# Gated expert layer, cross-attention and top-2 routed experts over token tiles

A Trainium2 kernel in raw Bass, and a series of changes to it. Each change is traced through the code, then its result is given.

The kernel keeps the 32 token tiles in `X`, prepares the attention matrices in a first phase, applies a layer of nine gated experts to every tile in `layer0`, and then runs `attention`, `router` and routed `experts` for two groups of 16 tiles. Each engine has its own instruction stream: the Tensor engine multiplies and transposes into eight PSUM banks, the Scalar and Vector engines evacuate them, and the DMA queues move weights and rows. In `experts` the 40 slot tiles per group pass through four `xs` buffers and two each of `xT`, `hs`, `hT` and `ys`, which are views of the one tensor `B`. Named semaphores order consumers behind producers and the reuse of a buffer behind its readers, and `meet` is a barrier between phases.

## The inputs

The reference program's inputs, by name, type and shape:

~~~text
x: float32 [4, 1024, 256]
ctx_1024: float32 [4, 64, 256]
L0_xattn_conv_w: float32 [4, 256, 256]
L0_xattn_conv_b: float32 [256]
L0_ffn_routing_W: float32 [8, 256]
L0_ffn_expert_bias: float32 [8]
L0_ffn_sW1: float32 [256, 128]
L0_ffn_sb1: float32 [128]
L0_ffn_sW2: float32 [128, 256]
L0_ffn_sb2: float32 [256]
L0_ffn_rW1: float32 [8, 256, 128]
L0_ffn_rb1: float32 [8, 128]
L0_ffn_rW2: float32 [8, 128, 256]
L0_ffn_rb2: float32 [8, 256]
L1_xattn_Wq: float32 [256, 1024]
L1_xattn_bq: float32 [1024]
L1_xattn_Wk: float32 [256, 1024]
L1_xattn_bk: float32 [1024]
L1_xattn_Wv: float32 [256, 1024]
L1_xattn_bv: float32 [1024]
L1_xattn_Wo: float32 [1024, 256]
L1_xattn_bo: float32 [256]
L1_ffn_Wr: float32 [256, 8]
L1_ffn_W1: float32 [8, 256, 384]
L1_ffn_W2: float32 [8, 384, 256]
L1_ffn_W3: float32 [8, 256, 384]
~~~

## The kernel

This version passes the check below. Parts that the changes do not touch are left out, as marked.

~~~python
from contextlib import ExitStack
import numpy as np
import concourse.bass as bass
from concourse import mybir
F32 = mybir.dt.float32
F32R = mybir.dt.float32r
BF16 = mybir.dt.bfloat16
I32 = mybir.dt.int32
ALU = mybir.AluOpType
ACT = mybir.ActivationFunctionType
AX = mybir.AxisListType
P = 128
NB, T, D = 4, 1024, 256
DC = D // P
S = 64
TILES = NB * T // P
GROUPS = 2
GT = TILES // GROUPS
BT = T // P
E = 8
E9 = E + 1
H0, H1 = 128, 384
QT = 4
QN = QT * P
QUADS = TILES // QT
UNITS = QUADS * E9
HC1 = H1 // P
XW = 260
SLOT_TILES = 2 * GT + E
NHEAD, DH = 16, 64
PAIRS = NHEAD // 2
HK = NHEAD * S
CONV = 512
RATE = 4
EPS = 1e-5
SMALL = 13
MAGIC = 1597463007.0
def build(nc, x, ctx_in, conv_w, conv_b, rout_w, rout_b, sw1, sb1, sw2, sb2, rw1, rb1, rw2, rb2,
          wq, bq, wk, bk, wv, bv, wo, bo, wr, w1, w2, w3, out):
    st = ExitStack()
    with st:
        st.enter_context(nc.allow_non_contiguous_dma(reason="bias columns and router weights, small"))
        def sb(name, shape, dt=F32, stack=st):
            return stack.enter_context(nc.sbuf_tensor(name, shape, dt))
        def sem(name):
            return st.enter_context(nc.semaphore(name))
        X = sb("X", [P, TILES, D])
        crow = sb("crow", [65, HK])
        zero4 = sb("zero4", [P, XW])
        def carve(mem, at, n, pattern=None, **k):
            v = mem[:, at:at + n]
            return v.rearrange(pattern, **k) if pattern else v
        ident = sb("ident", [P, P])
        ones = sb("ones", [P, P])
# ... lines 55 to 66 left out
        L = sb("L", [P, TILES, E])
        oh1, oh2, wk1, wk2 = (sb(n, [P, TILES, E]) for n in ("oh1", "oh2", "wk1", "wk2"))
        m1, m2, hot = (sb(n, [P, TILES]) for n in ("m1", "m2", "hot"))
        M = sb("M", [P, E, GT], BF16)
        segm = sb("segm", [P, E * GT])
        thr = sb("thr", [P, GT])
        slotno = sb("slotno", [P, SLOT_TILES])
        te, ti, ones8 = (sb(n, [P, E]) for n in ("te", "ti", "ones8"))
        wt = [sb(f"wt{k}", [P, GROUPS, GT]) for k in range(2)]
        slot = [sb(f"slot{k}", [P, GROUPS, GT], I32) for k in range(2)]
        eid_f = sb("eid_f", [P, SLOT_TILES])
        eid = sb("eid", [P, GROUPS, SLOT_TILES], I32)
        mx = sb("mx", [P, NHEAD])
        sm = sb("sm", [P, NHEAD])
# ... lines 81 to 83 left out
        C = sb("C", [S, D], stack=s1)[:, :]
# ... lines 85 to 88 left out
                              for n in ("kbd", "vbd", "ast", "vst"))
        convw_sb = sb("convw_sb", [P, RATE, DC, D], stack=s1)[:, :, :, :]
        ctxT = sb("ctxT", [P, DC, NB * S], stack=s1)[:, :, :]
        CT = sb("CT", [P, 2, D], stack=s1)[:, :, :]
        U = sb("U", [P, 2, D], stack=s1)[:, :, :]
        UT = sb("UT", [P, DC, NB * S], stack=s1)[:, :, :]
        s1.close()
        s2 = ExitStack()
        stage = sb("stage", [P, DC * E9 * H0 + E9 * D], stack=s2)
        w1_raw = stage[:, 0:DC * E9 * H0].rearrange("p (c e h) -> p c e h", c=DC, e=E9)
        w2_raw = stage[:, DC * E9 * H0:].rearrange("p (e n) -> p e n", e=E9)
        cfT = stage[0:2 * E9, 0:TILES * P].rearrange("p (q n) -> p q n", q=QUADS)
        b2_raw = sb("b2_raw", [2 * E9, D], stack=s2)
        w1h, w1l = (sb(n, [P, DC, E9, H0], F32R, s2) for n in ("w1h", "w1l"))
        w2h, w2l = (sb(n, [P, E9, D], F32R, s2) for n in ("w2h", "w2l"))
        b2h, b2l = (sb(n, [2 * E9, D], F32R, s2) for n in ("b2h", "b2l"))
        roh, rol = (sb(n, [P, DC, E], F32R, s2) for n in ("roh", "rol"))
        sel = sb("sel", [2 * E9, E9, P], F32R, s2)
        cf = sb("cf", [P, TILES, 2 * E9], F32R, s2)
        cfq = [sb(f"cfq{k}", [2 * E9, QN], F32R, s2) for k in range(2)]
        xh, xl = (sb(n, [P, QUADS, DC, QN], F32R, s2) for n in ("xh", "xl"))
        xnq = [sb(f"xnq{k}", [P, QT, D], stack=s2) for k in range(2)]
        hsl = [sb(f"hsl{k}", [P, QN], stack=s2) for k in range(2)]
        hg = [sb(f"hg{k}", [P, QN], stack=s2) for k in range(2)]
        hh = [sb(f"hh{k}", [P, QN], F32R, s2) for k in range(2)]
        hl = [sb(f"hl{k}", [P, QN], F32R, s2) for k in range(2)]
        s2.close()
        N = sb("N", [P, TILES, XW])
        w13_sb = sb("w13_sb", [P, DC, E, 2 * H1])
        w2_sb = sb("w2_sb", [P, HC1, E, D])
        A_sb = [sb(f"A{k}", [P, DC, HK])[:, :, :] for k in range(2)]
        VW_sb = [sb(f"VW{k}", [P, PAIRS, D])[:, :, :] for k in range(2)]
        B = sb("B", [P, 4608])
        pr = [carve(B, 1024 * k, 1024) for k in range(2)]
        prT = carve(B, 2048, 1024)
        xn_a = [carve(B, 3072 + 256 * k, 256) for k in range(2)]
        xnT_a = [carve(B, 3584 + 256 * k, 256, "p (c n) -> p c n", c=DC) for k in range(2)]
        xs = [carve(B, XW * k, XW) for k in range(4)]
        xT = [carve(B, 1040 + 256 * k, 256, "p (c n) -> p c n", c=DC) for k in range(2)]
        hs = [carve(B, 1552 + H1 * k, H1) for k in range(2)]
        hT = [carve(B, 2320 + H1 * k, H1, "p (c n) -> p c n", c=HC1) for k in range(2)]
        ys = [carve(B, 3088 + 256 * k, 256) for k in range(2)]
        wcol = carve(B, 3600, 4)
        xn4 = carve(B, 0, 1024, "p (t n) -> p t n", t=4)
        xnT4 = carve(B, 1024, 1024, "p (c n) -> p c n", c=DC)
        cmp = carve(B, 2048, SLOT_TILES * E, "p (j e) -> p j e", e=E)
        tot = carve(B, 1024, E * GT)
        inc = carve(B, 1152, E * GT)
        psum = st.enter_context(nc.psum_tensor("psum", [P, 8, 512], F32))
        bank = [psum[:, k, :] for k in range(8)]
        XS = [nc.dram_tensor(f"xs_dram{g}", [SLOT_TILES * P, XW], F32).ap() for g in range(GROUPS)]
        YS = [nc.dram_tensor(f"ys_dram{g}", [SLOT_TILES * P, D], F32).ap() for g in range(GROUPS)]
        AD = nc.dram_tensor("a_dram", [NB, P, DC, HK], F32).ap()
        VD = nc.dram_tensor("vw_dram", [NB, P, PAIRS, D], F32).ap()
        CD = nc.dram_tensor("c_dram", [NB, HK], F32).ap()
        names = """consts ctx_in u_in x_in0 x_in1 s_in0 s_in1 qk_in vo_in small_in l0_in l1_in zeroed
            u_norm ut_p ut_sb c_p c_sb s_norm c_put
            pre_t pre_ts wqt_p wqt_sb k_p k_sb v_p v_sb a_p a_sb a_out0 a_out1 c2_p c2_sb c2_out0 c2_out1 vw_p vw_sb vw_out0 vw_out1
            l_ro l_sel l_w l_b2h l_b2 l_xn l_tp l_xh l_xl l_lg l_cf l_cft l_cfa l_cfd
            l_cfq l_bc l_h l_hs l_hg l_hh l_hl l_y l_yq l_xu
            xn4_r n_cp t_p xt_a xt_d ro_p ro_sb
            spa spd r_m r_pt rout sc1 sc2
            xs_in0 xs_in1 xs_in2 xs_in3 e_tp e_xt e_h e_g e_hs e_hg e_htp e_ht e_y e_ys e_st0 e_st1
            av_in0 av_in1 a_xn a_tp a_xt a_lg a_sub a_ex a_pn a_ptp a_pta a_ptd a_o a_xu
            gat1 gat2 stored bar_pe bar_act bar_dve bar_sp""".split()
        s = {n: sem(n) for n in names}
        class Marks:
            def __init__(self, eng, own):
                self.eng, self.own, self.n = eng, own, 0
            def meet(self):
                self.n += 1
                self.eng.drain()
                self.eng.sem_inc(s[self.own], 1)
                for other in ("bar_pe", "bar_act", "bar_dve", "bar_sp"):
                    if other != self.own:
                        self.eng.wait_ge(s[other], self.n)
        block = st.enter_context(nc.Block())
        @block.sync
        def _(sp):
            meet = Marks(sp, "bar_sp").meet
            sp.dma_start(CT, ctx_in.rearrange("(q b) s d -> (b s) q d", q=2)).then_inc(s["ctx_in"], 16)
            for b in range(NB):
                sp.dma_start(U[S * (b % 2):S * (b % 2) + S, b // 2, :],
                             x[b, CONV:CONV + S, :]).then_inc(s["u_in"], 16)
            for g in range(GROUPS):
# ... lines 174 to 208 left out
            for g in range(GROUPS):
                sp.dma_start(XS[g].rearrange("(p r) d -> p r d", p=P),
                             zero4[:, :].rearrange("p (a d) -> p a d", a=1).to_broadcast([P, SLOT_TILES, XW])).then_inc(s["zeroed"], 16)
            meet()
            def experts(g):
                sp.wait_ge(s["sc1"], 16 * GT * (g + 1))
                sp.wait_ge(s["sc2"], 16 * GT * (g + 1))
                base = g * SLOT_TILES
                def load(j, b, early=False):
                    if not early:
                        sp.wait_ge(s["e_xt"], base + j - 3)
                    sp.dma_start(xs[b], XS[g][bass.ds(j * P, P), :]).then_inc(s[f"xs_in{b}"], 16)
                def store(j, b):
                    sp.wait_ge(s["e_ys"], base + j + 1)
                    sp.dma_start(YS[g][bass.ds(j * P, P), :], ys[b]).then_inc(s[f"e_st{b}"], 16)
                for j in range(4):
                    load(j, j, True)
                load(4, 0)
                load(5, 1)
                loops = (SLOT_TILES - 6) // 4
                with sp.Fori(0, loops) as h_:
                    i = h_ * 4
                    for r in range(4):
                        load(i + (r + 6), (r + 2) % 4)
                        store(i + r, r % 2)
                for j in range(4 * loops, SLOT_TILES):
                    if j + 6 < SLOT_TILES:
                        load(j + 6, (j + 6) % 4)
                    store(j, j % 2)
                for b in range(2):
                    sp.wait_ge(s[f"e_st{b}"], 8 * SLOT_TILES * (g + 1))
            for c in range(DC):
                sp.dma_start(w13_sb[:, c, :, 0:H1], w1[:, c * P:c * P + P, :].rearrange("e p h -> p e h")).then_inc(s["l1_in"], 16)
# ... lines 242 to 264 left out
        def _(po):
# ... lines 266 to 273 left out
            po.iota(thr[:, :], pattern=[[P, GT]], base=0, channel_multiplier=0,
                    allow_small_or_imprecise_dtypes=True)
            po.iota(slotno[:, :], pattern=[[1, SLOT_TILES]], base=0, channel_multiplier=0,
                    allow_small_or_imprecise_dtypes=True)
            po.memset(zero4[:, :], 0.0)
# ... lines 279 to 300 left out
            def after(n):
                for other in ("bar_pe", "bar_act", "bar_dve", "bar_sp"):
                    po.wait_ge(s[other], n)
# ... lines 304 to 314 left out
            def scatter(g):
# ... lines 316 to 318 left out
                for k in range(2):
# ... lines 320 to 322 left out
                    for t in range(GT):
                        po.indirect_dma_start(
                            XS[g], bass.IndirectOffsetOnAxis(ap=slot[k][:, g, t:t + 1], axis=0),
                            N[:, g * GT + t, :], None).then_inc(s[f"sc{k + 1}"], 16)
                    po.wait_ge(s[f"sc{k + 1}"], 16 * GT * (g + 1))
            def gather(g):
                for b in range(2):
                    po.wait_ge(s[f"e_st{b}"], 16 * (SLOT_TILES // 2) * (g + 1))
                for k in range(2):
                    for t in range(GT):
                        po.indirect_dma_start(
                            X[:, g * GT + t, :], None, YS[g],
                            bass.IndirectOffsetOnAxis(ap=slot[k][:, g, t:t + 1], axis=0),
                            compute_op=ALU.add).then_inc(s[f"gat{k + 1}"], 16)
                    po.wait_ge(s[f"gat{k + 1}"], 16 * GT * (g + 1))
# ... lines 338 to 342 left out
        def _(pe):
            meet = Marks(pe, "bar_pe").meet
            def mm(o, l, r, start, stop):
                return nc.tensor.matmul(o, l, r, start=start, stop=stop)
# ... lines 347 to 411 left out
            def layer0():
# ... lines 413 to 438 left out
                pe.wait_ge(s["l_cfa"], 1)
                pe.wait_ge(s["l_cfd"], 1)
                pe.wait_ge(s["l_w"], 2)
                pe.wait_ge(s["l_b2"], 1)
                pe.wait_ge(s["l_sel"], 1)
                def up(n, u, q, v, e, early):
# ... lines 445 to 450 left out
                    for i, (w, a) in enumerate(((w1h, xh), (w1h, xl), (w1l, xh))):
                        for c in range(DC):
                            last = nc.tensor.matmul(bank[3 + u % 2], w[:, c, e, :],
                                                    a[:, bass.ds(q, 1), c, :].rearrange("p a n -> p (a n)"),
                                                    start=i == c == 0, stop=i == 2 and c == DC - 1)
                    last.then_inc(s["l_h"], 1)
                def down(n, u, q, v, e, early):
                    pe.wait_ge(s["l_hl"], n + 1)
                    if e == 0 and not early:
                        pe.wait_ge(s["l_xu"], q - 1)
                    for t in range(QT):
# ... lines 462 to 470 left out
                def pair(h, first):
                    for u in range(2 * E9):
                        up(h * (2 * E9) + u, u, h * 2 + u // E9, u // E9, u % E9, first and u < 2)
                        w = u - 2
                        if w >= 0:
                            down(h * (2 * E9) + w, w, h * 2 + w // E9, w // E9, w % E9, first)
                        elif not first:
                            down(h * (2 * E9) + w, w + 2 * E9, h * 2 - 1, 1, w + E9, False)
                pair(0, True)
# ... lines 480 to 507 left out
            def experts(g):
                base = g * SLOT_TILES
                def xpose(j, b, b4, early=False):
                    pe.wait_ge(s[f"xs_in{b4}"], (j - b4) * 4 + 16 * (g * SLOT_TILES // 4 + 1))
                    if not early:
                        pe.wait_ge(s["e_xt"], base + j)
                    for c in range(DC):
                        last = nc.tensor.transpose(bank[0][:, c * P:c * P + P], xs[b4][:, c * P:c * P + P], ident[:, :])
                    last.then_inc(s["e_tp"], 1)
                def up(j, b, early=False):
                    ex = pe.value_load(eid[0:1, g, bass.ds(j, 1)], min_val=0, max_val=E - 1)
                    pe.wait_ge(s["e_xt"], base + j + 1)
                    if not early:
                        pe.wait_ge(s["e_hg"], base + j - 1)
                    for half, sm_name in enumerate(("e_h", "e_g")):
                        for c in range(DC):
                            last = mm(bank[2 + 2 * half + b][:, 0:H1], xT[b][:, c, :],
                                      w13_sb[:, c, bass.ds(ex, 1), half * H1:half * H1 + H1].rearrange("p a n -> p (a n)"),
                                      c == 0, c == DC - 1)
                        last.then_inc(s[sm_name], 1)
                def hpose(j, b, early=False):
                    pe.wait_ge(s["e_hg"], base + j + 1)
                    if not early:
                        pe.wait_ge(s["e_ht"], base + j - 1)
                    for c in range(HC1):
                        last = nc.tensor.transpose(bank[6 + b][:, c * P:c * P + P], hs[b][:, c * P:c * P + P], ident[:, :])
                    last.then_inc(s["e_htp"], 1)
                def down(j, b, early=False):
                    ex = pe.value_load(eid[0:1, g, bass.ds(j, 1)], min_val=0, max_val=E - 1)
                    pe.wait_ge(s["e_ht"], base + j + 1)
                    if not early:
                        pe.wait_ge(s["e_ys"], base + j)
                    for c in range(HC1):
                        last = mm(bank[1][:, 0:D], hT[b][:, c, :], w2_sb[:, c, bass.ds(ex, 1), :].rearrange("p a n -> p (a n)"),
                                  c == 0, c == HC1 - 1)
                    last.then_inc(s["e_y"], 1)
# ... lines 544 to 554 left out
                down(0, 0, True)
                with pe.Fori(0, (SLOT_TILES - 4) // 4) as h_:
                    i = h_ * 4
                    for r in range(4):
# ... lines 559 to 562 left out
                        down(i + (r + 1), b)
                z = SLOT_TILES - 1
                up(z, 1)
                hpose(z - 1, 0)
# ... lines 567 to 570 left out
            def attention(g):
                for k in range(2):
# ... lines 573 to 575 left out
                    def xpose(j, b, first):
                        pe.wait_ge(s["a_xn"], base + j + 1)
                        if not first:
                            pe.wait_ge(s["a_xt"], base + j)
                        for c in range(DC):
                            last = nc.tensor.transpose(bank[6][:, c * P:c * P + P], xn_a[b][:, c * P:c * P + P], ident[:, :])
                        last.then_inc(s["a_tp"], 1)
                    def logits(j, b, first):
                        pe.wait_ge(s["a_xt"], base + j + 1)
                        if not first:
                            pe.wait_ge(s["a_sub"], base + j - 1)
                        for h in range(2):
                            for c in range(DC):
                                mm(bank[2 * b + h], xnT_a[b][:, c, :], A_sb[k][:, c, 512 * h:512 * h + 512], c == 0, False)
                            last = mm(bank[2 * b + h], ones[32 * k:32 * k + 1, :], crow[32 * k:32 * k + 1, 512 * h:512 * h + 512], False, True)
                        last.then_inc(s["a_lg"], 1)
                    def ppose(j, b, first):
                        pe.wait_ge(s["a_pn"], base + j + 1)
                        if not first:
                            pe.wait_ge(s["a_pta"], base + j)
                            pe.wait_ge(s["a_ptd"], base + j)
                        for c in range(PAIRS):
                            last = nc.tensor.transpose(bank[4 + c // 4][:, (c % 4) * P:(c % 4) * P + P], pr[b][:, c * P:c * P + P], ident[:, :])
                        last.then_inc(s["a_ptp"], 1)
                    def values(j, b, first):
                        pe.wait_ge(s["a_pta"], base + j + 1)
                        pe.wait_ge(s["a_ptd"], base + j + 1)
                        if not first:
                            pe.wait_ge(s["a_xu"], base + j)
                        for c in range(PAIRS):
                            last = mm(bank[7][:, 0:D], prT[:, c * P:c * P + P], VW_sb[k][:, c, :], c == 0, c == PAIRS - 1)
                        last.then_inc(s["a_o"], 1)
# ... lines 608 to 643 left out
        def _(ac):
            meet = Marks(ac, "bar_act").meet
            act = nc.scalar.activation
            for dst, src in ((wk_sb, wk), (wq_sb, wq)):
                ac.dma_start(dst, src.rearrange("(c p) n -> p c n", p=P)).then_inc(s["qk_in"], 16)
# ... lines 649 to 661 left out
            ac.wait_ge(s["pre_t"], 1)
            act(ctxT, bank[0].rearrange("p (c n) -> p c n", c=DC), ACT.Copy).then_inc(s["pre_ts"], 1)
            for m in range(4):
                ac.wait_ge(s["wqt_p"], m + 1)
                act(wqT[:, 2 * m:2 * m + 2, :], bank[1 + m % 2].rearrange("p (j n) -> p j n", j=2), ACT.Copy).then_inc(s["wqt_sb"], 1)
            ac.wait_ge(s["ut_p"], 1)
            act(UT, bank[3].rearrange("p (c n) -> p c n", c=DC), ACT.Copy).then_inc(s["ut_sb"], 1)
            ac.wait_ge(s["c_p"], 1)
            act(C, bank[4][0:S, 0:D], ACT.Copy).then_inc(s["c_sb"], 1)
            ac.wait_ge(s["consts"], 2)
            ac.wait_ge(s["small_in"], 16 * SMALL)
            for j in range(PAIRS):
                for kind, bk_, dst, psem, done, bcol in (("k", 0, kbd, "k_p", "k_sb", 1), ("v", 1, vbd, "v_p", "v_sb", 2)):
                    ac.wait_ge(s[psem], j + 1)
                    if j >= 2:
                        if kind == "k":
                            ac.wait_ge(s["c2_p"], j - 1)
                        else:
                            ac.wait_ge(s["vw_p"], 2 * (j - 1))
                    for h in range(2):
                        r = slice(DH * h, DH * h + DH)
                        last = act(dst[j % 2][r, :].rearrange("p (b n) -> p b n", b=NB)[:, :, S * h:S * h + S],
                                   bank[bk_][r, 0:256].rearrange("p (b n) -> p b n", b=NB),
                                   ACT.Identity, bias=bcols[r, bcol, j:j + 1])
                    last.then_inc(s[done], 1)
                for c in range(DC):
                    ac.wait_ge(s["a_p"], DC * j + c + 1)
                    if j:
                        ac.wait_ge(s[f"a_out{c}"], 16 * j)
                    act(ast[c], bank[2 + c], ACT.Copy, scale=DH ** -0.5).then_inc(s["a_sb"], 1)
                ac.wait_ge(s["c2_p"], j + 1)
                if j >= 2:
                    ac.wait_ge(s[f"c2_out{j % 2}"], 16 * (j // 2))
                act(crow[0:1, 512 * (j % 2):512 * (j % 2) + 512], bank[4][0:1, :], ACT.Copy, scale=DH ** -0.5).then_inc(s["c2_sb"], 1)
                for h in range(2):
                    ac.wait_ge(s["vw_p"], 2 * j + h + 1)
                    if j:
                        ac.wait_ge(s[f"vw_out{h}"], 16 * j)
                    act(vst[h], bank[5 + h], ACT.Copy).then_inc(s["vw_sb"], 1)
            meet()
            def layer0():
                act(roh[:, :, :], roT[0][:, :, :], ACT.Copy).then_inc(s["l_xh"], 1)
                for q in range(QUADS):
                    ac.wait_ge(s["l_tp"], q + 1)
                    for c in range(DC):
                        act(xh[:, q, c, :], bank[2 * (q % 2) + c], ACT.Copy).then_inc(s["l_xh"], 1)
                ac.wait_ge(s["l0_in"], 16 * 10)
                act(b2h[:, :], b2_raw[:, :], ACT.Copy).then_inc(s["l_b2h"], 1)
                ac.wait_ge(s["spa"], 1)
                act(wk2[:, :, :], wk1[:, :, :], ACT.Exp)
                ac.drain()
                act(wk2[:, :, :], wk2[:, :, :], ACT.Ln, bias=1.0).then_inc(s["spd"], 1)
                ac.wait_ge(s["l_w"], 2)
                for q in range(QUADS // 2):
                    ac.wait_ge(s["l_cft"], q + 1)
                    act(cfT[:, q, :], bank[q][0:2 * E9, :], ACT.Copy)
                ac.drain()
                ac.sem_inc(s["l_cfa"], 1)
                def quad(q, v, early):
                    if not early:
                        ac.wait_ge(s["l_y"], q * E9 - E9)
                    else:
                        ac.wait_ge(s["l_cfd"], 1)
                    act(cfq[v][:, :], cfT[:, bass.ds(q, 1), :].rearrange("p a n -> p (a n)"), ACT.Copy).then_inc(s["l_cfq"], 1)
                def unit(n, u, e, early):
                    ac.wait_ge(s["l_h"], n + 1)
                    if not early:
                        ac.wait_ge(s["l_hg"], n - 1)
                    act(hsl[u % 2][:, :], bank[3 + u % 2], ACT.Silu, bias=b1c[:, e:e + 1]).then_inc(s["l_hs"], 1)
                    ac.wait_ge(s["l_hg"], n + 1)
                    if not early:
                        ac.wait_ge(s["l_y"], n - 1)
                    act(hh[u % 2][:, :], hg[u % 2][:, :], ACT.Copy).then_inc(s["l_hh"], 1)
                def pair(h, first):
                    for u in range(2 * E9):
                        if u % E9 == 0:
                            quad(h * 2 + u // E9, u // E9, first)
                        unit(h * (2 * E9) + u, u, u % E9, first and u < 2)
                pair(0, True)
                with ac.Fori(1, QUADS // 2) as h_:
                    pair(h_, False)
            def router(g):
                for q in range(4):
                    k = 4 * g + q
                    ac.wait_ge(s["xn4_r"], k + 1)
                    t0 = g * GT + 4 * q
                    act(N[:, t0:t0 + 4, 0:D], xn4, ACT.Copy).then_inc(s["n_cp"], 1)
                    ac.wait_ge(s["t_p"], k + 1)
                    if k:
                        ac.wait_ge(s["ro_p"], k)
                    act(xnT4[:, 0, :], bank[0], ACT.Copy).then_inc(s["xt_a"], 1)
                ac.wait_ge(s["spa"], g + 2)
                act(wt[1][:, g, :], wt[1][:, g, :], ACT.Exp).then_inc(s["spd"], 1)
            def experts(g):
                base = g * SLOT_TILES
                def xcopy(j, b, b4, early=False, fresh=False):
                    ac.wait_ge(s["e_tp"], base + j + 1)
                    if not early:
                        ac.wait_ge(s["e_g"], base + j - 1)
                    if not fresh:
                        ac.wait_ge(s["e_ys"], base + j - 3)
                    act(wcol[:, b4:b4 + 1], xs[b4][:, D:D + 1], ACT.Copy)
                    act(xT[b], bank[0][:, 0:D].rearrange("p (c n) -> p c n", c=DC), ACT.Copy).then_inc(s["e_xt"], 1)
                def silu(j, b, early=False):
                    ac.wait_ge(s["e_h"], base + j + 1)
                    if not early:
                        ac.wait_ge(s["e_htp"], base + j - 1)
                    act(hs[b], bank[2 + b][:, 0:H1], ACT.Silu).then_inc(s["e_hs"], 1)
                def scale(j, b, b4, early=False):
                    ac.wait_ge(s["e_y"], base + j + 1)
                    if not early:
                        ac.wait_ge(s[f"e_st{b}"], (j - b) * 8 + 8 * g * SLOT_TILES)
                    act(ys[b], bank[1][:, 0:D], ACT.Copy, scale=wcol[:, b4:b4 + 1]).then_inc(s["e_ys"], 1)
                xcopy(0, 0, 0, True, True)
                silu(0, 0, True)
                xcopy(1, 1, 1, True, True)
                silu(1, 1, True)
                xcopy(2, 0, 2, False, True)
                silu(2, 0)
                xcopy(3, 1, 3, False, True)
                scale(0, 0, 0, True)
                silu(3, 1)
                xcopy(4, 0, 0)
                scale(1, 1, 1, True)
                loops = (SLOT_TILES - 5) // 4
                with ac.Fori(0, loops) as h_:
                    i = h_ * 4
                    for r in range(4):
                        silu(i + (r + 4), r % 2)
                        xcopy(i + (r + 5), 1 - r % 2, (r + 1) % 4)
                        scale(i + (r + 2), r % 2, (r + 2) % 4)
                for j in range(4 * loops + 4, SLOT_TILES):
                    silu(j, j % 2)
                    if j + 1 < SLOT_TILES:
                        xcopy(j + 1, 1 - j % 2, (j + 1) % 4)
                    scale(j - 2, j % 2, (j - 2) % 4)
                scale(SLOT_TILES - 2, 0, 2)
                scale(SLOT_TILES - 1, 1, 3)
            def attention(g):
                for k in range(2):
                    b_ = 2 * g + k
                    base = b_ * BT
                    def xcopy(j, b, early):
                        ac.wait_ge(s["a_tp"], base + j + 1)
                        if not early:
                            ac.wait_ge(s["a_lg"], base + j - 1)
                        act(xnT_a[b], bank[6][:, 0:D].rearrange("p (c n) -> p c n", c=DC), ACT.Copy).then_inc(s["a_xt"], 1)
                    def expo(j, b):
                        ac.wait_ge(s["a_sub"], base + j + 1)
                        act(pr[b], pr[b], ACT.Exp).then_inc(s["a_ex"], 1)
                    def pcopy(j, b, early):
                        ac.wait_ge(s["a_ptp"], base + j + 1)
                        if not early:
                            ac.wait_ge(s["a_o"], base + j)
                        act(prT[:, 0:512], bank[4], ACT.Copy).then_inc(s["a_pta"], 1)
                    e0 = b_ == 0
                    xcopy(0, 0, e0)
                    xcopy(1, 1, e0)
                    expo(0, 0)
                    pcopy(0, 0, e0)
                    xcopy(2, 0, False)
                    expo(1, 1)
                    with ac.Fori(1, (BT - 2) // 2) as h_:
                        i = h_ * 2
                        for b in range(2):
                            pcopy(i + b - 1, 1 - b, False)
                            xcopy(i + b + 1, 1 - b, False)
                            expo(i + b, b)
                    z = BT - 2
                    pcopy(z - 1, 1, False)
                    xcopy(z + 1, 1, False)
                    expo(z, 0)
                    pcopy(z, 0, False)
                    expo(z + 1, 1)
                    pcopy(z + 1, 1, False)
            layer0()
            meet()
            for g in range(GROUPS):
                attention(g)
                router(g)
# ... lines 842 to 847 left out
        def _(ve):
            meet = Marks(ve, "bar_dve").meet
            tt, ts, stt = nc.vector.tensor_tensor, nc.vector.tensor_scalar, nc.vector.scalar_tensor_tensor
            def bc(v, n):
                return v.rearrange("p (a b) -> p a b", b=1).to_broadcast([P, v.shape[1], n])
            def rep(v, n):
                return v.rearrange("p (b a) -> p b a", b=1).to_broadcast([P, n, v.shape[1]])
            def rsqrt(o, v, tmp):
                ts(o.bitcast(I32), v.bitcast(I32), 1, None, ALU.logical_shift_right)
                ve.drain()
                ts(o.bitcast(I32), o.bitcast(I32), -1.0, MAGIC, ALU.mult, ALU.add)
                ve.drain()
                for _ in range(3):
                    stt(tmp, o, -0.5, v, ALU.mult, ALU.mult)
                    ve.drain()
                    tt(tmp, tmp, o, ALU.mult)
                    ve.drain()
                    stt(o, tmp, 1.5, o, ALU.add, ALU.mult)
                    ve.drain()
# ... lines 867 to 869 left out
                def col(k):
                    return stats[:, 0:w, k:k + 1].rearrange("p t a -> p (t a)")
# ... lines 872 to 883 left out
            def ln_stats(buf, t0, tiles):
                with ve.Fori(0, tiles // 4) as h_:
                    i = h_ * 4
                    for u in range(4):
                        nc.vector.bn_stats(stats[:, bass.ds(i + u, 1), :].rearrange("p a n -> p (a n)"),
                                           buf[:, bass.ds(t0 + i + u, 1), 0:D].rearrange("p a n -> p (a n)"))
                ln_finish(tiles)
            ve.wait_ge(s["u_in"], 16 * NB)
# ... lines 892 to 897 left out
            for g in range(GROUPS):
                ve.wait_ge(s[f"s_in{g}"], 16 * 8)
                ln_stats(N0, g * GT, GT)
                for t in range(GT):
                    r = S if t % BT == BT - 1 else P
                    v = N0[0:r, g * GT + t, :]
                    last = ts(v, v, mean[0:r, t:t + 1], rstd[0:r, t:t + 1], ALU.subtract, ALU.mult)
# ... lines 905 to 910 left out
            def first_max(src, m, oh, tiles):
                h = hot[:, 0:tiles]
                nc.vector.tensor_reduce(m, src, AX.X, ALU.max)
                ve.drain()
                tt(oh, src, bc(m, E), ALU.is_equal)
                ve.drain()
                tt(oh, oh, rep(prio[:, :], tiles), ALU.mult)
                ve.drain()
                nc.vector.tensor_reduce(h, oh, AX.X, ALU.max)
                ve.drain()
                tt(oh, oh, bc(h, E), ALU.is_equal)
                ve.drain()
            def top2(tiles):
                def fl(v):
                    return v[:, 0:tiles, :].rearrange("p t e -> p (t e)")
                first_max(L[:, 0:tiles, :], m1[:, 0:tiles], oh1[:, 0:tiles, :], tiles)
                stt(fl(wk1), fl(oh1), -3.0e38, fl(L), ALU.mult, ALU.add)
                ve.drain()
                first_max(wk1[:, 0:tiles, :], m2[:, 0:tiles], oh2[:, 0:tiles, :], tiles)
            def layer0():
# ... lines 931 to 933 left out
                def plane(o):
                    return ident[0:k2, o:o + E9].rearrange("p (e a) -> p e a", a=1).to_broadcast([k2, E9, P])
                tt(sel[:, :, :], plane(0), plane(E9), ALU.add).then_inc(s["l_sel"], 1)
                ln_stats(X, 0, TILES)
                def rows_in(q):
                    if q >= 2:
                        ve.wait_ge(s["l_tp"], q - 1)
                    for t in range(QT):
                        u = QT * q + t
                        last = ts(xnq[q % 2][:, t, :], X[:, u, :], mean[:, u:u + 1], rstd[:, u:u + 1], ALU.subtract, ALU.mult)
                    last.then_inc(s["l_xn"], 1)
# ... lines 945 to 986 left out
                ve.drain()
                ve.sem_inc(s["l_cfd"], 1)
                def unit(n, u, early):
                    ve.wait_ge(s["l_bc"], n + 1)
                    ve.wait_ge(s["l_hs"], n + 1)
                    if not early:
                        ve.wait_ge(s["l_hl"], n - 1)
                        ve.wait_ge(s["l_hh"], n - 1)
                    tt(hg[u % 2][:, :], bank[u % 2], hsl[u % 2][:, :], ALU.mult).then_inc(s["l_hg"], 1)
                    ve.wait_ge(s["l_hh"], n + 1)
                    if not early:
                        ve.wait_ge(s["l_y"], n - 1)
                    tt(hl[u % 2][:, :], hg[u % 2][:, :], hh[u % 2][:, :].bitcast(F32), ALU.subtract).then_inc(s["l_hl"], 1)
                def add(n, q, v):
                    ve.wait_ge(s["l_y"], n + 1)
                    for h in range(2):
                        x2 = X[:, bass.ds(q * QT + 2 * h, 2), :].rearrange("p t n -> p (t n)")
                        last = tt(x2, bank[(6, 7, 2, 5)[2 * v + h]], x2, ALU.add)
                    last.then_inc(s["l_xu"], 1)
                def pair(h, first):
                    for u in range(2 * E9):
                        n = h * (2 * E9) + u
                        unit(n, u, first and u < 2)
                        if u % E9 == 1 and not (first and u < E9):
                            add(n + (-2), h * 2 + (u // E9 - 1), 1 - u // E9)
                pair(0, True)
# ... lines 1013 to 1079 left out
            def experts(g):
                base = g * SLOT_TILES
                def gate(j, b):
                    ve.wait_ge(s["e_hs"], base + j + 1)
                    ve.wait_ge(s["e_g"], base + j + 1)
                    tt(hs[b], bank[4 + b][:, 0:H1], hs[b], ALU.mult).then_inc(s["e_hg"], 1)
                def hcopy(j, b, early=False):
                    ve.wait_ge(s["e_htp"], base + j + 1)
                    if not early:
                        ve.wait_ge(s["e_y"], base + j - 1)
                    nc.vector.tensor_copy(hT[b].rearrange("p c n -> p (c n)"), bank[6 + b][:, 0:H1]).then_inc(s["e_ht"], 1)
                gate(0, 0)
                gate(1, 1)
                hcopy(0, 0, True)
                gate(2, 0)
                hcopy(1, 1, True)
                gate(3, 1)
                hcopy(2, 0)
                with ve.Fori(2, SLOT_TILES // 2) as h_:
                    i = h_ * 2
                    for b in range(2):
                        gate(i + b, b)
                        hcopy(i + (b - 1), 1 - b)
                hcopy(SLOT_TILES - 1, 1)
            def attention(g):
                ln_stats(X, g * GT, GT)
                for k in range(2):
                    b_ = 2 * g + k
                    base = b_ * BT
                    def rows_in(j, b, early):
                        if not early:
                            ve.wait_ge(s["a_tp"], base + j - 1)
                        u = k * BT + j
                        ts(xn_a[b], X[:, bass.ds(g * GT + u, 1), :].rearrange("p a n -> p (a n)"),
                           mean[:, bass.ds(u, 1)], rstd[:, bass.ds(u, 1)], ALU.subtract, ALU.mult).then_inc(s["a_xn"], 1)
                    def shift(j, b, early):
                        ve.wait_ge(s["a_lg"], base + j + 1)
                        if not early:
                            ve.wait_ge(s["a_ptp"], base + j - 1)
                        lg = psum[:, 2 * b:2 * b + 2, :].rearrange("p a (h n) -> p (a h) n", n=S)
                        nc.vector.tensor_reduce(mx[:, :], lg, AX.X, ALU.max)
                        ve.drain()
                        tt(pr[b].rearrange("p (h n) -> p h n", n=S), lg, bc(mx[:, :], S), ALU.subtract).then_inc(s["a_sub"], 1)
                    def norm(j, b):
                        ve.wait_ge(s["a_ex"], base + j + 1)
                        v = pr[b].rearrange("p (h n) -> p h n", n=S)
                        nc.vector.tensor_reduce(sm[:, :], v, AX.X, ALU.add)
                        ve.drain()
                        nc.vector.reciprocal(sm[:, :], sm[:, :])
                        ve.drain()
                        tt(v, v, bc(sm[:, :], S), ALU.mult).then_inc(s["a_pn"], 1)
                    def pcopy(j, early):
                        ve.wait_ge(s["a_ptp"], base + j + 1)
                        if not early:
                            ve.wait_ge(s["a_o"], base + j)
                        nc.vector.tensor_copy(prT[:, 512:], bank[5]).then_inc(s["a_ptd"], 1)
                    def add(j):
                        ve.wait_ge(s["a_o"], base + j + 1)
                        v = X[:, bass.ds(g * GT + k * BT + j, 1), :].rearrange("p a n -> p (a n)")
                        tt(v, bank[7][:, 0:D], v, ALU.add).then_inc(s["a_xu"], 1)
# ... lines 1140 to 1179 left out
_INS = ['x', 'ctx_1024', 'L0_xattn_conv_w', 'L0_xattn_conv_b', 'L0_ffn_routing_W', 'L0_ffn_expert_bias', 'L0_ffn_sW1',
# ... lines 1181 to 1183 left out
def kernel(**inputs):
# ... lines 1185 to 1190 left out
    for name in _INS:
        a = _np.ascontiguousarray(inputs[name])
        arrays[f"in_{name}_dram"] = a
        args.append(nc.dram_tensor(f"in_{name}_dram", a.shape, _mybir.dt.from_np(a.dtype), kind="ExternalInput").ap())
    args.append(nc.dram_tensor("out_0_dram", (NB, T, D), _mybir.dt.float32, kind="ExternalOutput").ap())
# ... lines 1196 to 1199 left out
~~~

## The check

Each version is built for the chip and then run in the instruction-level simulator with its race detector on. The run must end, and the outputs must be finite and agree with the reference within bounds. A version can fail by a data race (a PSUM bank conflict among them), a semaphore race, a deadlock, NaN or inf, wrong values, a read of memory that it has not written, or a refusal by the build. The simulator fills memory that was never written with NaN and refuses most reads of bytes that still belong to an earlier tile.

## Change 1, to the kernel above

~~~diff
--- before.py
+++ after.py
@@ -128,7 +128,7 @@
         hs = [carve(B, 1552 + H1 * k, H1) for k in range(2)]
         hT = [carve(B, 2320 + H1 * k, H1, "p (c n) -> p c n", c=HC1) for k in range(2)]
         ys = [carve(B, 3088 + 256 * k, 256) for k in range(2)]
-        wcol = carve(B, 3600, 4)
+        wcol = carve(B, 3600, SLOT_TILES)
         xn4 = carve(B, 0, 1024, "p (t n) -> p t n", t=4)
         xnT4 = carve(B, 1024, 1024, "p (c n) -> p c n", c=DC)
         cmp = carve(B, 2048, SLOT_TILES * E, "p (j e) -> p j e", e=E)
@@ -717,11 +717,10 @@
                     act(cfT[:, q, :], bank[q][0:2 * E9, :], ACT.Copy)
                 ac.drain()
                 ac.sem_inc(s["l_cfa"], 1)
+                ac.wait_ge(s["l_cfd"], 1)
                 def quad(q, v, early):
                     if not early:
                         ac.wait_ge(s["l_y"], q * E9 - E9)
-                    else:
-                        ac.wait_ge(s["l_cfd"], 1)
                     act(cfq[v][:, :], cfT[:, bass.ds(q, 1), :].rearrange("p a n -> p (a n)"), ACT.Copy).then_inc(s["l_cfq"], 1)
                 def unit(n, u, e, early):
                     ac.wait_ge(s["l_h"], n + 1)
@@ -754,49 +753,48 @@
                 act(wt[1][:, g, :], wt[1][:, g, :], ACT.Exp).then_inc(s["spd"], 1)
             def experts(g):
                 base = g * SLOT_TILES
-                def xcopy(j, b, b4, early=False, fresh=False):
+                def xcopy(j, b, b4, early=False):
                     ac.wait_ge(s["e_tp"], base + j + 1)
                     if not early:
                         ac.wait_ge(s["e_g"], base + j - 1)
-                    if not fresh:
-                        ac.wait_ge(s["e_ys"], base + j - 3)
-                    act(wcol[:, b4:b4 + 1], xs[b4][:, D:D + 1], ACT.Copy)
+                    act(wcol[:, bass.ds(j, 1)], xs[b4][:, D:D + 1], ACT.Copy)
                     act(xT[b], bank[0][:, 0:D].rearrange("p (c n) -> p c n", c=DC), ACT.Copy).then_inc(s["e_xt"], 1)
                 def silu(j, b, early=False):
                     ac.wait_ge(s["e_h"], base + j + 1)
                     if not early:
                         ac.wait_ge(s["e_htp"], base + j - 1)
                     act(hs[b], bank[2 + b][:, 0:H1], ACT.Silu).then_inc(s["e_hs"], 1)
-                def scale(j, b, b4, early=False):
+                def scale(j, b, early=False):
+                    ac.wait_ge(s["e_xt"], base + j + 1)
                     ac.wait_ge(s["e_y"], base + j + 1)
                     if not early:
                         ac.wait_ge(s[f"e_st{b}"], (j - b) * 8 + 8 * g * SLOT_TILES)
-                    act(ys[b], bank[1][:, 0:D], ACT.Copy, scale=wcol[:, b4:b4 + 1]).then_inc(s["e_ys"], 1)
-                xcopy(0, 0, 0, True, True)
+                    act(ys[b], bank[1][:, 0:D], ACT.Copy, scale=wcol[:, bass.ds(j, 1)]).then_inc(s["e_ys"], 1)
+                xcopy(0, 0, 0, True)
                 silu(0, 0, True)
-                xcopy(1, 1, 1, True, True)
+                xcopy(1, 1, 1, True)
                 silu(1, 1, True)
-                xcopy(2, 0, 2, False, True)
+                xcopy(2, 0, 2)
                 silu(2, 0)
-                xcopy(3, 1, 3, False, True)
-                scale(0, 0, 0, True)
+                xcopy(3, 1, 3)
+                scale(0, 0, True)
                 silu(3, 1)
                 xcopy(4, 0, 0)
-                scale(1, 1, 1, True)
+                scale(1, 1, True)
                 loops = (SLOT_TILES - 5) // 4
                 with ac.Fori(0, loops) as h_:
                     i = h_ * 4
                     for r in range(4):
                         silu(i + (r + 4), r % 2)
                         xcopy(i + (r + 5), 1 - r % 2, (r + 1) % 4)
-                        scale(i + (r + 2), r % 2, (r + 2) % 4)
+                        scale(i + (r + 2), r % 2)
                 for j in range(4 * loops + 4, SLOT_TILES):
                     silu(j, j % 2)
                     if j + 1 < SLOT_TILES:
                         xcopy(j + 1, 1 - j % 2, (j + 1) % 4)
-                    scale(j - 2, j % 2, (j - 2) % 4)
-                scale(SLOT_TILES - 2, 0, 2)
-                scale(SLOT_TILES - 1, 1, 3)
+                    scale(j - 2, j % 2)
+                scale(SLOT_TILES - 2, 0)
+                scale(SLOT_TILES - 1, 1)
             def attention(g):
                 for k in range(2):
                     b_ = 2 * g + k
~~~

The change widens `wcol` to one column per slot tile, indexed by `j`, replaces the `e_ys` wait in `xcopy` with an `e_xt` wait in `scale`, and hoists the `l_cfd` wait out of `quad`. Two things are to be checked: whether the wider `wcol` overlaps no part of `B` live during `experts`, and whether each `wcol` column stays intact from its `xcopy` until its `scale` reads it.

`SLOT_TILES` is 2 * 16 + 8 = 40, so `wcol` spans columns 3600 to 3639 of the 4608 in `B`. The other views used in `experts` lie below it; the highest, `ys`, ends at 3599. Only `xnT_a[0]`, 3584 to 3839, shares the columns, and it serves `attention`, whose last `expo` waits for `a_sub`, raised by `shift` behind the last `a_lg`. Its readers are done, so nothing live is overlapped.

`xcopy(j)` alone writes column j in a group. `scale(j)` waits for `e_xt` at base + j + 1, raised by the `xT` copy that follows the `wcol` copy; the Trainium skill's PSUM page calls ScalarE's queue strict FIFO. In the loop `xcopy(i + 5)` precedes `scale(i + 2)`, and outside it too each `xcopy(j)` stands ahead of its `scale(j)`, so the wait is always met. Group 1's loads follow the wait for 320 on each `e_st`, hence every `scale` of group 0.

The hoisted `l_cfd` wait stands directly after `ac.sem_inc(s["l_cfa"], 1)`, where `quad(0, 0, True)` made it, so it blocks nothing new.

Verdict: it passes the check.

Result: the version passed the check.

## Change 2, to the kernel above

~~~diff
--- before.py
+++ after.py
@@ -720,8 +720,6 @@
                 def quad(q, v, early):
                     if not early:
                         ac.wait_ge(s["l_y"], q * E9 - E9)
-                    else:
-                        ac.wait_ge(s["l_cfd"], 1)
                     act(cfq[v][:, :], cfT[:, bass.ds(q, 1), :].rearrange("p a n -> p (a n)"), ACT.Copy).then_inc(s["l_cfq"], 1)
                 def unit(n, u, e, early):
                     ac.wait_ge(s["l_h"], n + 1)
~~~

The change removes the `l_cfd` wait that `quad` made on its early calls in the Scalar engine's `layer0`. Two things are to be checked: whether the slices of `cfT` read by the early calls are written and drained by the Scalar engine itself, and whether every later `quad` read of a Vector-written slice of `cfT` is ordered behind `l_cfd` through `l_y`.

`for q in range(QUADS // 2)` has the Scalar engine copy `bank[q]` into `cfT[:, q, :]` for q = 0 to 3, and `ac.drain()` follows. `first` is true only in `pair(0, True)`, where `u % E9 == 0` holds at u = 0 and u = 9. The early calls are therefore `quad(0, 0, True)` and `quad(1, 1, True)`. They read slices 0 and 1, written by the same engine ahead of its own drain, so no Vector write is involved.

Slices 4 to 7 lie outside that loop and are read in the trips h = 2 and h = 3; `quad(4)` waits for `l_y` at 4 * 9 - 9 = 27. Long before it, `unit` for n = 0 waits for `l_h` at 1. The Tensor engine raises `l_h` on the last matmul of `up`, called after `pe.wait_ge(s["l_cfd"], 1)`. The Vector engine raises `l_cfd` only after `ve.drain()`. Its slices are thus finished before the Scalar engine passes its first unit, and the later reads are ordered.

Verdict: it passes the check.

Result: the version passed the check.

## Change 3, on top of change 1

~~~diff
--- before.py
+++ after.py
@@ -787,7 +787,7 @@
                     for r in range(4):
                         silu(i + (r + 4), r % 2)
                         xcopy(i + (r + 5), 1 - r % 2, (r + 1) % 4)
-                        scale(i + (r + 2), r % 2)
+                        scale(i + (r + 2), r % 2, (r + 2) % 4)
                 for j in range(4 * loops + 4, SLOT_TILES):
                     silu(j, j % 2)
                     if j + 1 < SLOT_TILES:
~~~

The change passes `(r + 2) % 4` as a third positional argument to `scale` inside the Scalar engine's `experts` loop. Two things are to be checked: whether every `scale` in the loop reads the `wcol` column that `xcopy` wrote for the same `j`, and whether every `scale` in the loop waits on `e_st0` or `e_st1` until the earlier store has finished reading `ys[b]`.

In the loop, j is i + r + 2, and `scale` indexes `wcol[:, bass.ds(j, 1)]` after waiting for `e_xt` at base + j + 1. `xcopy(j)` filled that column and raised that count earlier in the queue; for j = 2 this is `xcopy(2, 0, 2)` ahead of the loop. The new argument does not enter the index, so the first place holds.

The signature is `scale(j, b, early=False)`, so the third argument binds to `early`. `(r + 2) % 4` is 2, 3, 0, 1 for r = 0 to 3, and every non-zero value skips the wait on `e_st{b}`. In group 0 the first trip calls `scale(2, 0, 2)`, which waits only for `e_xt` and `e_y` at 3. `e_y` comes from `down(2)`, which waits for `e_ys`, not for a store. `store(0, 0)` reads `ys[0]` by DMA, and nothing holds the Scalar engine until its 16 on `e_st0` arrive.

The write into `ys[0]` can meet that read. `ys[1]` loses its wait too, from j = 3 to the end of the loop, later in the queue.

Verdict: it fails with a data race.

Result: the version failed with a data race.

~~~text
RaceCondition: Single-core race (core 0)
WRITE(B) without proper synchronization with prior op READ(B) that updates e_st0 to 16, but this WRITE only waited on e_st0 >= 0. The prior op is SDMA packets on HWDGE queue of SP (qSPDynamicHW) engines 0,1,2,3,4,5,6,7,8,9,10,11,12,13,14,15 (#103 on engine 0).
Prior Instruction I-254 :  SP DMACopy out=[dt.float32@ys_dram0_set:R[SP_tmp_252][[256, 128], [1, 256]], R64[SP_bcreg1_lo:SP_bcreg1_hi]] in=[dt.float32@B_set+3088:[[4608, 128], [1, 256]], R64[SP_bcreg1_lo:SP_bcreg1_hi]] queue=qSPDynamicHW mode=Copy oob_is_err=True cce_op=AluOpType.bypass single_packet=False ant_dge_precooked=True  update:S[e_st0]+=16
[cut]
~~~

## Change 4, on top of change 1

~~~diff
--- before.py
+++ after.py
@@ -717,7 +717,6 @@
                     act(cfT[:, q, :], bank[q][0:2 * E9, :], ACT.Copy)
                 ac.drain()
                 ac.sem_inc(s["l_cfa"], 1)
-                ac.wait_ge(s["l_cfd"], 1)
                 def quad(q, v, early):
                     if not early:
                         ac.wait_ge(s["l_y"], q * E9 - E9)
~~~

The change removes the single `l_cfd` wait that the Scalar engine made in `layer0` before its first `quad`. Two things are to be checked: whether every `quad` read of a slice of `cfT` written by the Vector engine is ordered behind that write by `l_y` and the Tensor engine's own `l_cfd` wait, and whether the first pair's `quad` calls read only slices that the Scalar engine wrote and drained.

`pe.wait_ge(s["l_cfd"], 1)` stands ahead of `pair(0, True)` in the Tensor engine's `layer0`, so no matmul of `up` issues before the Vector engine has passed `ve.drain()` and `ve.sem_inc(s["l_cfd"], 1)`. The Scalar engine's own loop covers slices 0 to 3 of `cfT`; slice 4 is first read by `quad(4)` in trip h = 2 of `ac.Fori(1, QUADS // 2)`. That call waits for `l_y` at 27, and two pairs of 18 `unit` calls precede it, the last waiting for `l_h` at 36. Each increment of `l_h` comes from a matmul of `up` behind the Tensor engine's `l_cfd` wait, so the Vector writes are complete when slices 4 to 7 are read.

The first pair calls `quad` at u = 0 and u = 9, with q = 0 and q = 1. The Scalar engine copied both slices from `bank[0]` and `bank[1]`, and `ac.drain()` lies between those copies and the calls. The calls read no other engine's write, so the removed wait ordered nothing that they read.

Verdict: it passes the check.

Result: the version passed the check.

## Change 5, on top of change 1

~~~diff
--- before.py
+++ after.py
@@ -792,9 +792,9 @@
                     silu(j, j % 2)
                     if j + 1 < SLOT_TILES:
                         xcopy(j + 1, 1 - j % 2, (j + 1) % 4)
-                    scale(j - 2, j % 2)
-                scale(SLOT_TILES - 2, 0)
-                scale(SLOT_TILES - 1, 1)
+                    scale(j - 2, j % 2, (j - 2) % 4)
+                scale(SLOT_TILES - 2, 0, 2)
+                scale(SLOT_TILES - 1, 1, 3)
             def attention(g):
                 for k in range(2):
                     b_ = 2 * g + k
~~~

The change passes a third positional argument to the `scale` calls that follow the Scalar engine's loop in `experts`. Two things are to be checked: whether each of these calls still waits on `e_st0` or `e_st1` until the earlier store from `ys[b]` has completed, and whether each call reads the `wcol` column that `xcopy` filled for its own `j`.

`loops` is (40 - 5) // 4 = 8, so the tail runs j = 36 to 39 and its first `scale` call is `scale(34, 0, 2)`. The signature is `scale(j, b, early=False)`: the 2 binds to `early` and the wait on `e_st0` is skipped. That wait would have asked for 34 * 8 = 272, the seventeenth store from `ys[0]`, which is `store(32, 0)`. The last `e_st0` wait before it, in `scale(32, 0)`, asked for 256. `e_y` at 35 comes from `down(34)`, which waits for `e_ys` and for no store.

So the Scalar engine may write `ys[0]` while the DMA of `store(32, 0)` still reads it, a data race. The Trainium skill's DMA page states that only the full 16 means a transfer is done. The calls for j = 35, 37, 38 and 39 skip their wait too, but come later in the queue; j = 36 passes 0 and keeps it.

At the second place, `xcopy(34)` filled column 34 in the loop at i = 28, r = 1, and `scale` indexes by j behind `e_xt`, so the columns are right.

Verdict: it fails with a data race.

Result: the version failed with a data race.

~~~text
RaceCondition: Single-core race (core 0)
WRITE(B) without proper synchronization with prior op READ(B) that updates e_st0 to 272, but this WRITE only waited on e_st0 >= 256. The prior op is SDMA packets on HWDGE queue of SP (qSPDynamicHW) engines 0,1,2,3,4,5,6,7,8,9,10,11,12,13,14,15 (#167 on engine 0).
Prior Instruction I-320 :  SP DMACopy wait:S[e_ys]>=33 out=[dt.float32@ys_dram0_set+1048576:[[256, 128], [1, 256]]] in=[dt.float32@B_set+3088:[[4608, 128], [1, 256]]] queue=qSPDynamicHW mode=Copy oob_is_err=True cce_op=AluOpType.bypass single_packet=False ant_dge_precooked=True  update:S[e_st0]+=16
[cut]
~~~
